# A change to a kernel

A Trainium2 kernel in raw Bass. Each change is traced through the code before it is run; then its result is given, and at the end why.

## The inputs

From the reference program:

~~~python
kernel_name = 'mk_decoder_postln_d4_seqx_r8_c1f794'
~~~

The reference program's inputs, by name, type and shape:

~~~text
x: float32 [32, 64, 256]
ctx_2048: float32 [32, 64, 256]
L0_attn_Wq: float32 [256, 256]
L0_attn_bq: float32 [256]
L0_attn_Wk: float32 [128, 256]
L0_attn_bk: float32 [128]
L0_attn_Wv: float32 [128, 256]
L0_attn_bv: float32 [128]
L0_attn_Wo: float32 [256, 256]
L0_attn_bo: float32 [256]
L0_attn_rand_matrix: float32 [8, 16]
L0_xattn_w: float32 [256]
L0_xattn_u: float32 [256]
L0_ffn_gate_w: float32 [16, 256]
L0_ffn_w_gate_up: float32 [16, 256, 352]
L0_ffn_w_down: float32 [16, 176, 256]
L0_ffn_shared_gate_up: float32 [256, 704]
L0_ffn_shared_down: float32 [352, 256]
L1_attn_W_qkvz: float32 [256, 12288]
L1_attn_W_ba: float32 [256, 64]
L1_attn_conv_w: float32 [8192, 4]
L1_attn_dt_bias: float32 [32]
L1_attn_A_log: float32 [32]
L1_attn_norm_weight: float32 [128]
L1_attn_W_out: float32 [4096, 256]
L1_xattn_Wq: float32 [256, 256]
L1_xattn_Wk: float32 [256, 256]
L1_xattn_Wv: float32 [256, 256]
L1_ffn_w1: float32 [1024, 256]
L1_ffn_b1: float32 [1024]
L1_ffn_w2: float32 [256, 1024]
L1_ffn_b2: float32 [256]
L2_attn_Wq: float32 [256, 1024]
L2_attn_Wk: float32 [256, 1024]
L2_attn_Wv: float32 [256, 2048]
L2_attn_Wg: float32 [256, 2048]
L2_attn_Ws: float32 [256, 1024]
L2_attn_Wo: float32 [2048, 256]
L2_attn_g_norm_weight: float32 [128]
L2_xattn_decay: float32 []
L2_xattn_W_in: float32 [256, 256]
L2_xattn_b_in: float32 [256]
L2_xattn_W_out: float32 [256, 256]
L2_xattn_b_out: float32 [256]
L2_xattn_gamma: float32 [256]
L2_xattn_beta: float32 [256]
L2_ffn_gate_w: float32 [64, 256]
L2_ffn_gu_w: float32 [64, 128, 256]
L2_ffn_dp_w: float32 [64, 256, 64]
L2_ffn_sh_gate_w: float32 [64, 256]
L2_ffn_sh_up_w: float32 [64, 256]
L2_ffn_sh_down_w: float32 [256, 64]
L2_ffn_sh_gate1_w: float32 [1, 256]
L3_attn_Wq: float32 [256, 256]
L3_attn_bq: float32 [256]
L3_attn_Wk: float32 [256, 256]
L3_attn_bk: float32 [256]
L3_attn_Wv: float32 [256, 256]
L3_attn_bv: float32 [256]
L3_attn_Wo: float32 [256, 256]
L3_attn_bo: float32 [256]
L3_ffn_W_router: float32 [256, 8]
L3_ffn_We_gate: float32 [8, 256, 176]
L3_ffn_We_up: float32 [8, 256, 176]
L3_ffn_We_down: float32 [8, 176, 256]
L3_ffn_Ws_gate: float32 [256, 352]
L3_ffn_Ws_up: float32 [256, 352]
L3_ffn_Ws_down: float32 [352, 256]
~~~

## The kernel

This version passes the check below. Parts that the changes do not touch are left out, as marked.

~~~python
from contextlib import ExitStack
import numpy as np
import concourse.bass as bass
from concourse import mybir
P = 128
SEQ = 64
BATCH = 32
D = 256
NTOK = BATCH * SEQ
TILES = NTOK // P
KC = D // P
BLK = 512
NBLK = NTOK // BLK
TPB = BLK // P
LN_EPS = 1e-5
F32 = mybir.dt.float32
ALU = mybir.AluOpType
# ... lines 18 to 24 stand in the diff
        self.nc, self.name, self.ctx, self.sems = nc, name, ExitStack(), []
    def __enter__(self):
        self.ctx.__enter__()
        return self
    def __exit__(self, *a):
        if self.sems and a[0] is None:
            with self.nc.Block() as block:
                @block.sync
                def _(sp):
                    for s in self.sems:
                        sp.sem_clear(s)
        return self.ctx.__exit__(*a)
    def sb(self, name, shape):
        return self.ctx.enter_context(self.nc.sbuf_tensor(f"{self.name}_{name}", list(shape), F32))
    def ps(self, name, shape):
        return self.ctx.enter_context(self.nc.psum_tensor(f"{self.name}_{name}", list(shape), F32))
    def sem(self, name):
        self.sems.append(self.ctx.enter_context(self.nc.semaphore(f"{self.name}_{name}")))
        return self.sems[-1]
class Count:
    def __init__(self, eng, sem, per=0, turn=0):
        self.eng, self.sem, self.per, self.turn, self.n = eng, sem, per, turn, 0
    def __call__(self, ins):
        self.n += 1
        ins.then_inc(self.sem, 1)
        self.eng.wait_ge(self.sem, self.turn * self.per + self.n if self.per else self.n)
    def end(self):
        assert not self.per or self.n == self.per, f"{self.sem}: {self.n} steps in a pass, not {self.per}"
def prime(eng, *sems):
    for s in sems:
        eng.sem_inc(s, 1)
# ... lines 56 to 58 left out
def rows(ap, n):
    p, m = ap.shape
    return ap.rearrange("p (o m) -> p o m", o=1).to_broadcast([p, n, m])
def cols(ap, m):
    p, n = ap.shape
    return ap.rearrange("p (n o) -> p n o", o=1).to_broadcast([p, n, m])
def dyn(i, n):
    return bass.ds(i * n, n)
def load(nc, pairs, sem):
    with nc.Block() as block:
        @block.sync
        def _(sp):
            for dst, src in pairs:
                sp.dma_start(dst, src).then_inc(sem, 16)
            sp.wait_ge(sem, 16 * len(pairs))
class Norm:
    def __init__(self, st, u=""):
# ... lines 76 to 78 left out
        self.var_ready, self.std_ready = st.sem(f"var_ready{u}"), st.sem(f"std_ready{u}")
def normalise(dve, step, N, g, signal):
# ... lines 81 to 88 left out
    dve.scalar_tensor_tensor(N.var[:, :], N.gap[:, :], 0.25, N.var[:, :], ALU.mult, ALU.add).then_inc(N.var_ready, 1)
# ... lines 90 to 101 left out
def residual_norm(nc, G, tag, out=None):
    W = TPB
    with Stage(nc, f"ln{tag}") as st:
# ... lines 105 to 108 left out
        dve_step, var_ready, std_ready, scaled, normed, turned, stored = (
            st.sem(m) for m in ("step", "var_ready", "std_ready", "scaled", "normed", "turned", "stored"))
        of = lambda g: slice(g * W, (g + 1) * W)
        with nc.Block() as block:
            @block.vector
            def _(dve):
                step = Count(dve, dve_step)
                def spread(g):
# ... lines 117 to 122 left out
                    part = lambda i: stats[:, of(g), i]
# ... lines 124 to 174 left out
                def _(pe):
                    for g in range(NBLK):
                        pe.wait_ge(normed, g + 1)
                        for c in range(KC):
                            for t in range(W):
                                last = pe.transpose(pT[g][:, c, t * P:(t + 1) * P], G.x_tok[:, g * W + t, c * P:(c + 1) * P],
                                                    G.ident[:, :])
                        last.then_inc(turned, 1)
            else:
                @block.sync
                def _(sp):
                    for g in range(NBLK):
                        sp.wait_ge(normed, g + 1)
                        sp.dma_start(out[:, of(g), :], G.x_tok[:, of(g), :]).then_inc(stored, 16)
                    sp.wait_ge(stored, NBLK * 16)
# ... lines 190 to 195 left out
        def _(pe):
            for t in range(TILES):
                for k in range(KC):
                    last = pe.matmul(pl[t // HALF_T][:, t % HALF_T, :], G.xT[:, k, t * P:(t + 1) * P], gate[:, k, :],
                                     start=(k == 0), stop=(k == KC - 1))
                if t % HALF_T == HALF_T - 1:
                    last.then_inc(made, 1)
        @block.vector
        def _(dve):
            for u in range(2):
                dve.wait_ge(made, u + 1)
                dve.tensor_copy(logits[:, u * HALF_T:(u + 1) * HALF_T, :], pl[u][:, :, :]).then_inc(taken, 1)
class Route:
    def __init__(self, st, E, top, width):
        self.E, self.top = E, top
# ... lines 211 to 213 left out
        self.shifted, self.exped = st.sem("shifted"), st.sem("exped")
def mark_best(dve, step, R, value):
    for t in range(TILES):
        last = dve.max(R.best[:, t, :], value[:, t, 0:R.E])
# ... lines 218 to 221 left out
        last = dve.match_replace(R.left[:, t, :], R.best[:, t, :], value[:, t, 0:R.E], -3.0e38)
# ... lines 223 to 233 left out
    best, cmp, tie, rank, keep, before = groups
# ... lines 235 to 254 left out
def route_wide(dve, step, R):
    E = R.E
# ... lines 257 to 264 left out
def gated_experts(nc, G, tag, d):
    W, WO = d[f"{tag}_in_w"], d[f"{tag}_out_w"]
    FT = W.shape[0]
    E = EXPERTS[tag]
    E1 = E + 1
    EW = d[f"{tag}_gate"].shape[2]
    TOP = {"f0": 4, "f2": 8, "f3": 2}[tag]
    DEEP = 3
    N = NBLK * FT
# ... lines 274 to 276 left out
        gate, combT = st.sb("gate", [P, KC, EW]), st.sb("combT", [E1, NTOK])
# ... lines 278 to 285 left out
        py = [st.ps(f"py{u}", [P, TPB, D]) for u in range(2)]
# ... lines 287 to 417 left out
                def add_y(b):
                    dve.wait_ge(y_made, b + 1)
                    x = G.x_tok[:, b * TPB:(b + 1) * TPB, :]
                    dve.tensor_tensor(x, x, py[b % 2][:, :, :], ALU.add).then_inc(y_taken, 1)
# ... lines 422 to 454 left out
def random_feature_attention(nc, G, tag, d):
# ... lines 456 to 459 left out
    HQ, HK, HD, NF = 16, 8, 16, 8
# ... lines 461 to 464 left out
        w, wo = st.sb("w", [P, KC, 2 * BLK]), st.sb("wo", [P, KC, D])
# ... lines 466 to 470 left out
        xr, sq = ring("xr", [P, NC3, BLK]), ring("sq", [P, NC3, BLK])
# ... lines 472 to 476 left out
        o, back = ring("o", [P, HQ * HD]), ring("back", [P, D])
        oT = st.sb("oT", [P, KC, P])
# ... lines 479 to 637 left out
                    dve.tensor_reduce(o[t % 2][:, :], prod[:, :, :], AX.X, ALU.add).then_inc(z["o_ready"], 1)
                def add_y(t):
                    dve.wait_ge(z["y_made"], t + 1)
                    dve.tensor_tensor(G.x_tok[:, t, :], G.x_tok[:, t, :], pY, ALU.add).then_inc(z["y_taken"], 1)
# ... lines 642 to 736 left out
        B = {m: st.sb(m, [P, BATCH, S1]) for m in names}
        no, a, e = st.sb("no", [P, BATCH, SEQ]), st.sb("a", [P, BATCH, SEQ]), st.sb("e", [P, BATCH, SEQ])
        yT = st.sb("yT", [P, KC, NTOK])
        py = st.ps("py", [P, TILES, D])
# ... lines 741 to 749 left out
            def _(sp):
                for c in range(KC):
                    if c:
                        sp.wait_ge(v_used, c)
                    sp.dma_start(vT[:, :], d["ctxT"][:, c, :]).then_inc(v_here, 16)
# ... lines 755 to 769 left out
                    step(dve.scalar_tensor_tensor(cur["a2"], prev["o"], w, cur["o"], ALU.add, ALU.subtract))
# ... lines 771 to 802 left out
            def _(pe):
                for c in range(KC):
                    pe.wait_ge(made, c + 1)
                    for t in range(TILES):
                        ins = pe.transpose(py[:, t, c * P:(c + 1) * P], yT[:, c, t * P:(t + 1) * P], G.ident[:, :])
                        if t % TPB == TPB - 1:
                            ins.then_inc(turned, 1)
# ... lines 810 to 813 left out
        w1, w2 = st.sb("w1", [P, KC * FF]), st.sb("w2", [P, FT * D])
        q1, q2 = st.sb("q1", [P, KC, FF]), st.sb("q2", [P, FT, D])
        b1, b2, ones = st.sb("b1", [P, FT]), st.sb("b2", [1, D]), st.sb("ones", [1, P])
        allp = st.sb("allp", [P, P])
        part, thr = st.sb("part", [P, 2]), st.sb("thr", [P, 2, 2])
# ... lines 819 to 821 left out
        py, psum = st.ps("py", [P, TPB, D]), st.ps("psum", [P, 2])
# ... lines 823 to 842 left out
            def _(pe):
                pe.wait_ge(parted, 1)
                pe.matmul(psum[:, :], allp[:, :], part[:, :], start=True, stop=True).then_inc(summed, 1)
# ... lines 846 to 848 left out
        y_made, y_taken = st.sem("y_made"), st.sem("y_taken")
# ... lines 850 to 905 left out
        load(nc, loads, st.sem("loaded"))
        dstep, kept, averaged, barred, b_ready = st.sem("dstep"), st.sem("kept"), st.sem("averaged"), st.sem("barred"), st.sem("b_ready")
# ... lines 908 to 914 left out
                def _(act):
                    act.activation(keep[:, :], decay[:, :], ACT.Sigmoid).then_inc(kept, 1)
# ... lines 917 to 971 left out
            def _(act):
                with act.Fori(0, NBLK) as g:
                    norm_root(act, N, g)
# ... lines 975 to 988 left out
    W, B = ([i[f"L0_attn_{n}{m}"] for m in "qkv"] for n in ("W", "b"))
# ... lines 990 to 1014 left out
    H, HD, EPS, GR, MINE = 32, 8, 1e-6, 4, 4
# ... lines 1016 to 1022 left out
        sq = [st.sb(f"sq{i}", [P, BLK]) for i in range(NS)]
# ... lines 1024 to 1072 left out
                    pool.tensor_tensor(G.x_tok[:, t, :], G.x_tok[:, t, :], o[t % 2][:, :], ALU.add).then_inc(z["y_added"], 1)
# ... lines 1074 to 1098 left out
                def keep_v(t):
                    dve.wait_ge(z["v_made"], t + 1)
                    dve.tensor_copy(v[:, t, :, 0:HD], pV[t % 2].rearrange("p (h e) -> p h e", e=HD)).then_inc(z["v_kept"], 1)
# ... lines 1102 to 1250 left out
        qT, kT = st.sb("qT", [P, KC, NTOK]), st.sb("kT", [P, KC, NTOK])
# ... lines 1252 to 1258 left out
        kx, S, E, mx, o = (ring(m, s) for m, s in (("kx", [P, KC, QUART, P]), ("S", [P, H, SEQ]), ("E", [P, H, SEQ]),
                                                   ("mx", [P, H]), ("o", [P, D])))
        rden = ring("rden", [P, 2, HH])
        ET, oT = st.sb("ET", [P, HH, P]), st.sb("oT", [P, KC, P])
# ... lines 1263 to 1325 left out
                def keep_v(t):
                    dve.wait_ge(z["v_made"], t + 1)
                    dve.tensor_tensor(v[:, t, :, 0:HD], pV[t % 2].rearrange("p (h e) -> p h e", e=HD),
                                      bv[:, :].rearrange("p (h e) -> p h e", e=HD), ALU.add).then_inc(z["v_kept"], 1)
# ... lines 1330 to 1352 left out
                    dve.tensor_tensor(s[:, :, :], s[:, :, :], cols(mx[t % 2][:, :], SEQ), ALU.subtract).then_inc(z["shifted"], 1)
# ... lines 1354 to 1368 left out
                def add_y(t):
                    dve.wait_ge(z["y_made"], t + 1)
                    dve.wait_ge(z["bo_added"], t // TPB + 1)
                    dve.tensor_tensor(G.x_tok[:, t, :], G.x_tok[:, t, :], pY[:, 0:D], ALU.add).then_inc(z["y_taken"], 1)
# ... lines 1373 to 1439 left out
                def turn_o(t):
                    pe.wait_ge(z["o_ready"], t + 1)
                    if t:
                        pe.wait_ge(z["ot_kept"], t)
                    for c in range(KC):
                        last = pe.transpose(pOT[:, c * P:(c + 1) * P], o[t % 2][:, c * P:(c + 1) * P], G.ident[:, :])
                    last.then_inc(z["o_turned"], 1)
# ... lines 1447 to 1472 left out
def feature_attention(nc, G, tag, d):
    HD, GR, QUADS, UNITS = 8, 4, 4, 8
# ... lines 1475 to 1477 left out
    with Stage(nc, tag) as st:
# ... lines 1479 to 1495 left out
        with nc.Block() as block:
# ... lines 1497 to 1510 left out
            def _(pool):
                def add_to_x(t):
                    pool.wait_ge(z["o_ready"], t + 1)
                    pool.tensor_tensor(G.x_tok[:, t, :], G.x_tok[:, t, :], o[t % 2][:, :], ALU.add).then_inc(z["y_added"], 1)
# ... lines 1515 to 1519 left out
                for t in range(TILES):
                    if t >= 2:
                        pool.wait_ge(z["attended"], (t - 1) * 2 * QUADS)
                    for c in range(KC):
                        dst = vz[t % 2][:, c, :].rearrange("p (g j q) -> p g j q", g=GR, q=WIDE)[:, :, :, 0:HD]
                        src = ctxT[:, c, t * P:(t + 1) * P].rearrange("p (g j e) -> p g j e", g=GR, j=GR)
# ... lines 1526 to 1562 left out
                    dve.tensor_tensor(o[t % 2][:, :], pO[:, 0:D], rec[:, :], ALU.mult).then_inc(z["o_ready"], 1)
# ... lines 1564 to 1578 left out
            def _(pe):
# ... lines 1580 to 1602 left out
                def both(t, k, side):
# ... lines 1604 to 1616 left out
                    last.then_inc(z["shifted"], 1)
# ... lines 1618 to 1625 left out
                def attend(t, k, out):
                    c, half = parts[k]
                    pe.wait_ge(z["exped"], 2 * (t * QUADS + k + 1))
                    if k == 0 and out is pO:
                        pe.wait_ge(z["v_ready"], (t + 1) * KC)
                        if t:
                            pe.wait_ge(z["o_ready"], t)
# ... lines 1633 to 1659 left out
MIXERS.update({"x1": rms_heads_attention, "a3": causal_attention, "x3": feature_attention})
def more_layouts(a, i):
# ... lines 1662 to 1664 left out
    both = np.concatenate([i["L1_xattn_Wk"], i["L1_xattn_Wv"]], axis=0)
    a["x1_wq"], a["x1_wk"], a["x1_wv"] = (feature_major(w) for w in (i["L1_xattn_Wq"], both[0::2], both[1::2]))
    pair = np.arange(256).reshape(-1, 2)[:, ::-1].reshape(-1)
    wq, bq, wk, bk = (i[f"L3_attn_{m}"] for m in ("Wq", "bq", "Wk", "bk"))
    for n, w in (("wq", wq), ("wqr", wq[pair]), ("wk", wk), ("wkr", wk[pair]), ("wv", i["L3_attn_Wv"]), ("wo", i["L3_attn_Wo"])):
        a[f"a3_{n}"] = feature_major(w)
    a["a3_bias"] = np.ascontiguousarray(np.stack([column(b) for b in (bq, bq[pair], bk, bk[pair])], axis=1))
# ... lines 1672 to 1683 left out
    spread[:, np.arange(P), head, :] = i["ctx_2048"].reshape(TILES, P, D)
    one_at = 8 * ((np.arange(4) + 1) % 4)
    a["x3_row_of"] = (np.arange(P)[:, None] % 32 == one_at[None, :]).astype(np.float32)
    a["x3_kone"] = np.where(a["x3_row_of"][None, :, :, None] > 0, np.float32(1.0), spread)
def slot_attention(nc, G, tag, d):
    H, DK, DV, M = 16, 64, 128, 64
# ... lines 1690 to 1947 stand in the diff
MIXERS["a2"] = slot_attention
def delta_gates(nc, G, tag, d, c_all, b_all, c_rows):
    NV = 32
    with Stage(nc, tag + "g") as st:
        w, ba = st.sb("w", [P, KC, 2 * NV]), st.sb("ba", [P, TILES, 2 * NV])
        dt, a_log, upto = st.sb("dt", [P, NV]), st.sb("a_log", [P, NV]), st.sb("upto", [P, SEQ])
# ... lines 1954 to 1956 left out
        load(nc, [(w[:, :, :], d["a1_w_ba"]), (dt[:, :], d["a1_dt"].to_broadcast([P, NV])),
                  (a_log[:, :], d["a1_a_log"].to_broadcast([P, NV])), (upto[:, :], d["upto64"])], st.sem("loaded"))
        tile_logits(nc, G, st, w, 2 * NV, ba)
        dstep, sized, exped, summed, logged, beta = (st.sem(m) for m in ("dstep", "sized", "exped", "summed", "logged", "beta"))
        g_made, c_made, c_kept, c_turned, ct_kept, c_away, c_sorted = (st.sem(m) for m in (
            "g_made", "c_made", "c_kept", "c_turned", "ct_kept", "c_away", "c_sorted"))
        pc, pt = st.ps("pc", [P, BLK]), st.ps("pt", [P, TPB, P])
        by_pass = lambda ap: ap.rearrange("p (k b) (t h) -> p (b t) k h", k=16, h=2)
        by_head = lambda ap: ap.rearrange("p t (k h) -> p t k h", h=2)
        with nc.Block() as block:
            @block.vector
            def _(dve):
                step = Count(dve, dstep)
                step(dve.tensor_tensor(x[:, :, :], ba[:, :, NV:2 * NV], rows(dt[:, :], TILES), ALU.add))
                dve.scalar_tensor_tensor(e[:, :, :], x[:, :, :], -1.0, x[:, :, :], ALU.mult, ALU.max).then_inc(sized, 1)
                dve.wait_ge(exped, 1)
# ... lines 1973 to 1976 left out
                step(dve.reciprocal(u[:, :, :], u[:, :, :]))
# ... lines 1978 to 1981 left out
                step(dve.tensor_tensor(x[:, :, :], x[:, :, :], rows(a_log[:, :], TILES), ALU.mult))
                dve.wait_ge(beta, 1)
                dve.tensor_copy(by_pass(g_all[:, :].rearrange("p (n j) -> p n j", j=2 * TPB)), by_head(x[:, :, :])).then_inc(g_made, 1)
# ... lines 1985 to 1990 left out
            def _(pe):
                pe.wait_ge(g_made, 1)
                for r in (slice(0, SEQ), slice(SEQ, P)):
# ... lines 1994 to 2010 left out
            def _(act):
                act.wait_ge(sized, 1)
                act.activation(e[:, :, :], e[:, :, :], ACT.Exp, scale=-1.0)
                act.activation(a_log[:, :], a_log[:, :], ACT.Exp).then_inc(exped, 1)
                act.wait_ge(summed, 1)
                act.activation(ln[:, :, :], u[:, :, :], ACT.Ln).then_inc(logged, 1)
                act.activation(ba[:, :, 0:NV], ba[:, :, 0:NV], ACT.Sigmoid).then_inc(beta, 1)
def gated_delta(nc, G, tag, d):
    NK, DV, TAPS = 16, 128, 4
    PROBS, SEQS = 2 * TPB, BLK // SEQ
    BLOCKS = NK * NBLK
    HALF = SEQ // 2
    EPS = 1e-6
    TURN, MERGE, BACK = 1, 8, 9
    STEPS = BLOCKS + BACK
    SLOTS, STATS = 8, 16
    with Stage(nc, tag) as st:
# ... lines 2028 to 2032 left out
        pair = lambda name, shape: [st.sb(f"{name}{u}", shape) for u in range(2)]
        w, wz, wo, cw = pair("w", [P, KC, 4 * P]), pair("wz", [P, KC, 2 * P]), pair("wo", [P, 2, D]), pair("cw", [P, 4, TAPS])
        gain, one = st.sb("gain", [P, 1]), st.sb("one", [P, 1])
# ... lines 2036 to 2041 left out
        sq = st.sb("sq", [P, BLK])
# ... lines 2043 to 2046 left out
        bk, stat, scale = st.sb("bk", [P, PROBS]), st.sb("stat", [P, PROBS]), st.sb("scale", [P, PROBS])
        N, A = st.sb("N", [P, SLOTS, PROBS, SEQ]), st.sb("A", [P, SLOTS, PROBS, SEQ])
# ... lines 2049 to 2054 left out
        M, zs = st.sb("M", [P, PROBS, SEQ]), st.sb("zs", [P, 2, BLK])
        og, osq = st.sb("og", [P, 2, BLK]), st.sb("osq", [P, 2, BLK])
        f = [st.ps(f"f{j}", [P, BLK]) for j in range(2)]
        wide, b2 = st.ps("wide", [P, 2 * BLK]), [st.ps(f"b{j}", [P, BLK]) for j in range(2)]
# ... lines 2059 to 2071 left out
        with nc.Block() as block:
            @block.sync
            def _(sp):
# ... lines 2075 to 2090 left out
                def blocks_out(n):
# ... lines 2092 to 2095 left out
                    for s in range(2):
                        for q in range(2):
                            at = b * 32 + (s * 2 + q) * PROBS
# ... lines 2099 to 2103 left out
                def blocks_in(kh):
# ... lines 2105 to 2109 left out
                    for b in range(NBLK):
                        if kh:
                            sp.wait_ge(z["m_made"], (kh - 1) * NBLK + b + 1)
                        for s in range(2):
                            for q in range(2):
                                at = b * 32 + (s * 2 + q) * PROBS
# ... lines 2116 to 2166 left out
                    pool.tensor_scalar(wo[u][:, :, :], wo[u][:, :, :], gain[:, 0:1], None, ALU.mult).then_inc(z["wo_scaled"], 1)
# ... lines 2168 to 2187 left out
                def keep_v(n):
                    act.wait_ge(z["rooted"], n + 1)
                    act.wait_ge(z["v_turned"], n + 1)
                    for t in range(TPB):
                        last = act.activation(V[:, n % SLOTS, 2 * t:2 * t + 2, :], v3(wide[:, t * D:(t + 1) * D], DV), ACT.Copy,
                                              scale=rt[:, n % STATS, 0, TPB + t:TPB + t + 1])
                    last.then_inc(z["v_kept"], 1)
                def square_o(n):
                    act.wait_ge(z["og_made"], n + 1)
                    act.activation(osq[:, :, :], og[:, :, :], ACT.Square).then_inc(z["osq_made"], 1)
                def root_o(n):
                    act.wait_ge(z["var_ready"], n + 1)
                    act.activation(stat[:, :], stat[:, :], ACT.Sqrt).then_inc(z["o_rooted"], 1)
# ... lines 2201 to 2300 left out
                    dve.tensor_tensor(four(A[:, n % SLOTS]), four(E[:, :, :]), both(kq), ALU.mult).then_inc(z["a_ready"], 1)
# ... lines 2302 to 2314 left out
                def variance(n):
                    dve.wait_ge(z["ssq_made"], n + 1)
                    step(dve.tensor_tensor(v3(stat[:, :], 2), v3(eb[:, 0:PROBS], 2), cols(ss[:, n % STATS, 1, 0:TPB], 2), ALU.mult))
                    dve.tensor_scalar(stat[:, :], stat[:, :], 1.0 / DV, EPS, ALU.mult, ALU.add).then_inc(z["var_ready"], 1)
# ... lines 2319 to 2511 left out
    qk = cw[:2 * NK * P].reshape(2, NK, P, 4)
# ... lines 2513 to 2527 left out
    G = Globals()
    with Stage(nc, "g") as st:
        G.x_tok, G.y = st.sb("x_tok", [P, TILES, D]), st.sb("y", [P, TILES, D])
        G.xT = st.sb("xT", [P, KC, NTOK])
        G.ident, G.zero = st.sb("ident", [P, P]), st.sb("zero", [P, BLK])
# ... lines 2533 to 2565 left out
    I = 176
# ... lines 2567 to 2600 left out
~~~

## The check

Each version is built for the chip and then run in the instruction-level simulator with its race detector on. The run must end, and the outputs must be finite and agree with the reference within bounds. A version can fail by a data race, a semaphore race, a deadlock, NaN or inf, wrong values, a read of memory that it has not written, or a refusal by the build. The simulator fills memory that was never written with NaN and refuses most reads of bytes that still belong to an earlier tile. The race detector takes semaphore waits and drains, with what follows from them, as order. Queue order serves between TensorE's matmuls and transposes, except in the row-tile case below; on another engine it does not order a compute instruction's write after an earlier compute instruction's read, whatever the distance. It also counts as data races, when nothing orders them, two engines on one PSUM bank and 32-partition quadrant, reads included; two matmuls from different row tiles of one tiling mode into one bank and quadrant; and two Pool instructions in which different Q7 cores both read or both write the same 16 partitions, the cores being counted from each operand's start partition. A wait on an engine's compute instruction covers its earlier compute instructions. Most reads of SBUF or PSUM bytes last written under another tensor's name are refused, padding included.

## Change 1, to the kernel above

~~~diff
--- before.py
+++ after.py
@@ -18,7 +18,7 @@
 ACT = mybir.ActivationFunctionType
 AX = mybir.AxisListType
 EXPERTS = {"f0": 16, "f2": 64, "f3": 8}
-ADDS_TO_X = {"x3", "x1", "a0", "a3", "a1", "f0", "f2", "f3"}
+ADDS_TO_X = {"a2", "x3", "x1", "a0", "a3", "a1", "f0", "f2", "f3"}
 WIDTH = {"f0": 176, "f2": 64, "f3": 176}
 class Stage:
     def __init__(self, nc, name):
@@ -1690,258 +1690,317 @@
     HP = H // 2
     PROBS = TPB * 2
     PASSES = HP * NBLK
-    FRONT_STEPS, BACK_STEPS = 6, 2
     EPS = 1e-5
     CLAMP = 32.0
     with Stage(nc, tag) as st:
-        w = st.sb("w", [P, KC, 3 * P + 4 * P])
-        wo = st.sb("wo", [P, 2, D])
-        tri, qmask, gain = st.sb("tri", [P, P]), st.sb("qmask", [P, P]), st.sb("gain", [P, DV])
-        load(nc, [(tri[:, :], d["causal_T"]), (qmask[:, :], d["causal_T_scaled"]),
-                  (gain[:, :], d["a2_gain"].to_broadcast([P, DV]))], st.sem("loaded"))
-        xt = st.sb("xt", [P, KC, BLK])
-        qT, kT, esT = st.sb("qT", [P, BLK]), st.sb("kT", [P, BLK]), st.sb("esT", [P, BLK])
-        es = st.sb("es", [P, TPB, P])
+        pair = lambda name, shape: [st.sb(f"{name}{u}", shape) for u in range(2)]
+        w, wo = pair("w", [P, KC, 7 * P]), pair("wo", [P, 2, D])
+        tri, qmask, gain = st.sb("tri", [P, P]), st.sb("qmask", [P, P]), st.sb("gain", [P, 1])
+        qT, kT, esT = st.sb("qT", [P, BLK]), st.sb("kT", [P, BLK]), pair("esT", [P, BLK])
+        es, pzT = st.sb("es", [P, TPB, P]), st.sb("pzT", [P, TPB, P])
         v, gate = st.sb("v", [P, TPB, 2 * DV]), st.sb("gate", [P, TPB, 2 * DV])
         A, B = st.sb("A", [P, PROBS, P]), st.sb("B", [P, PROBS, P])
         rz, ok = st.sb("rz", [P, PROBS, M]), st.sb("ok", [P, PROBS, M])
-        pzT, top, stat = st.sb("pzT", [P, TPB, P]), st.sb("top", [P, PROBS]), st.sb("stat", [P, PROBS])
+        top, stat = st.sb("top", [P, PROBS]), st.sb("stat", [P, PROBS])
         o, sq, oT = st.sb("o", [P, PROBS, DV]), st.sb("sq", [P, PROBS, DV]), st.sb("oT", [P, PROBS, P])
-        b0, b1, b2, b3 = (st.ps(f"b{j}", [P, BLK]) for j in range(4))
-        w0, w1 = st.ps("w0", [P, 2 * BLK]), st.ps("w1", [P, 2 * BLK])
-        names = ("w_here", "wo_here", "copied", "projected", "qk_kept", "clipped", "es_ready", "es_turned", "es_kept", "a_made",
-                 "a_ready", "ok_made", "shifted", "exped", "pz_ready", "pz_turned", "pz_kept", "v_made", "v_kept", "g_made",
-                 "gate_kept", "b_made", "b_ready", "o_made", "o_taken", "gated", "squared", "var_ready", "rooted", "o_ready",
-                 "o_turned", "ot_kept", "y_made", "done", "y_zero", "front_step", "back_step")
+        qk, vb, og = (st.ps(m, [P, 2 * BLK]) for m in ("qk", "vb", "og"))
+        b2, b3 = st.ps("b2", [P, BLK]), st.ps("b3", [P, BLK])
+        names = ("w_here0", "w_here1", "wo_here0", "wo_here1", "wo_scaled", "const_here", "s_made", "qk_made", "qk_kept", "clipped",
+                 "es_ready", "es_turned", "es_kept", "pz_ready", "pz_turned", "pz_kept", "b_made", "b_ready", "a_made", "a_ready",
+                 "z_made", "z_inverted", "ok_made", "ok_taken", "shifted", "exped", "o_made", "squared", "gated", "var_ready", "rooted",
+                 "o_ready", "o_turned", "ot_kept", "v_made", "v_kept", "g_made", "gate_kept", "y_made", "y_added", "step")
         z = {m: st.sem(m) for m in names}
         w8 = lambda ap, n: ap.rearrange("p (j n) -> p j n", n=n)
-        def passes(eng, front_only, body):
-            front_only()
-            with eng.Fori(0, PASSES - 1) as n:
-                body(n, n + 1)
-            body(PASSES - 1, None)
+        is_pass = lambda n: 0 <= n < PASSES
         with nc.Block() as block:
             @block.sync
             def _(sp):
-                with sp.Fori(0, HP) as hp:
-                    sp.wait_ge(z["g_made"], hp * NBLK + 1)
-                    sp.dma_start(w[:, :, :], d["a2_w"][dyn(hp, 1)].rearrange("o p k n -> (o p) k n")).then_inc(z["w_here"], 16)
-                    sp.wait_ge(z["y_made"], hp * NBLK + 1)
-                    sp.dma_start(wo[:, :, :], d["a2_wo"][dyn(hp, 1)].rearrange("o p k n -> (o p) k n")).then_inc(z["wo_here"], 16)
+                def fetch(hp):
+                    u = hp % 2
+                    if hp >= 2:
+                        sp.wait_ge(z["g_made"], 2 * NBLK * (hp - 1))
+                    sp.dma_start(w[u][:, :, :], d["a2_w"][hp]).then_inc(z[f"w_here{u}"], 16)
+                    if hp >= 2:
+                        sp.wait_ge(z["y_made"], NBLK * (hp - 1))
+                    sp.dma_start(wo[u][:, :, :], d["a2_wo"][hp]).then_inc(z[f"wo_here{u}"], 16)
+                fetch(0)
+                for to, src in ((tri[:, :], d["causal_T"]), (qmask[:, :], d["causal_T_scaled"]), (gain[:, :], d["a2_gain_col"])):
+                    sp.dma_start(to, src).then_inc(z["const_here"], 16)
+                for hp in range(1, HP):
+                    fetch(hp)
+            @block.gpsimd
+            def _(pool):
+                pool.wait_ge(z["const_here"], 48)
+                for hp in range(HP):
+                    pool.wait_ge(z[f"wo_here{hp % 2}"], (hp // 2 + 1) * 16)
+                    pool.tensor_scalar(wo[hp % 2][:, :, :], wo[hp % 2][:, :, :], gain[:, 0:1], None, ALU.mult).then_inc(z["wo_scaled"], 1)
             @block.scalar
             def _(act):
-                prime(act, z["ot_kept"])
-                def copy_x(m):
-                    act.wait_ge(z["g_made"], m + 1)
-                    act.copy(xt[:, :, :], G.xT[:, :, dyn(m % NBLK, BLK)]).then_inc(z["copied"], 1)
-                def keep_projected(m):
-                    act.wait_ge(z["projected"], m + 1)
-                    act.copy(qT[:, :], b0[:, :])
-                    act.copy(kT[:, :], b1[:, :]).then_inc(z["qk_kept"], 1)
+                def exp_s(m):
                     act.wait_ge(z["clipped"], m + 1)
-                    act.activation(esT[:, :], esT[:, :], ACT.Exp).then_inc(z["es_ready"], 1)
+                    act.activation(esT[m % 2][:, :], esT[m % 2][:, :], ACT.Exp).then_inc(z["es_ready"], 1)
+                def keep_qk(m):
+                    act.wait_ge(z["qk_made"], m + 1)
+                    if m:
+                        act.wait_ge(z["a_made"], m)
+                    act.copy(qT[:, :], qk[:, 0:BLK])
+                    act.copy(kT[:, :], qk[:, BLK:2 * BLK]).then_inc(z["qk_kept"], 1)
+                def keep_es(m):
                     act.wait_ge(z["es_turned"], m + 1)
-                    act.copy(es[:, :, :], w8(b3[:, :], P)).then_inc(z["es_kept"], 1)
+                    act.copy(es[:, :, :], w8(og[:, 0:BLK], P)).then_inc(z["es_kept"], 1)
+                def keep_pz(n):
+                    act.wait_ge(z["pz_turned"], n + 1)
+                    act.copy(pzT[:, :, :], w8(b3[:, :], P)).then_inc(z["pz_kept"], 1)
+                def square_o(n):
+                    act.wait_ge(z["o_made"], n + 1)
+                    act.activation(sq[:, :, :], w8(og[:, :], DV), ACT.Square).then_inc(z["squared"], 1)
+                def root_o(n):
+                    act.wait_ge(z["var_ready"], n + 1)
+                    act.activation(stat[:, :], stat[:, :], ACT.Sqrt).then_inc(z["rooted"], 1)
+                def keep_v(m):
+                    act.wait_ge(z["v_made"], m + 1)
+                    act.copy(v[:, :, :], w8(vb[:, :], 2 * DV)).then_inc(z["v_kept"], 1)
+                def keep_ot(n):
+                    act.wait_ge(z["o_turned"], n + 1)
+                    act.copy(oT[:, :, :], w8(qk[:, :], P)).then_inc(z["ot_kept"], 1)
                 def exp_ok(m):
                     act.wait_ge(z["shifted"], m + 1)
                     act.activation(ok[:, :, :], ok[:, :, :], ACT.Exp).then_inc(z["exped"], 1)
-                def keep_v(m):
-                    act.wait_ge(z["v_made"], m + 1)
-                    act.copy(v[:, :, :], w8(w0[:, :], 2 * DV)).then_inc(z["v_kept"], 1)
-                def keep_gate(m):
-                    act.wait_ge(z["g_made"], m + 2)
-                    act.activation(gate[:, :, :], w8(w1[:, :], 2 * DV), ACT.Silu).then_inc(z["gate_kept"], 1)
-                def front_only():
-                    copy_x(0)
-                    keep_projected(0)
-                    exp_ok(0)
-                    keep_v(0)
-                    keep_gate(0)
-                def body(n, m):
-                    f = m is not None
-                    if f:
-                        copy_x(m)
-                    act.wait_ge(z["pz_turned"], n + 1)
-                    act.copy(pzT[:, :, :], w8(b3[:, :], P)).then_inc(z["pz_kept"], 1)
-                    if f:
-                        keep_projected(m)
-                    act.wait_ge(z["o_made"], n + 1)
-                    act.activation(sq[:, :, :], w8(w1[:, :], DV), ACT.Square).then_inc(z["squared"], 1)
-                    act.wait_ge(z["var_ready"], n + 1)
-                    act.activation(stat[:, :], stat[:, :], ACT.Sqrt).then_inc(z["rooted"], 1)
-                    if f:
-                        keep_v(m)
-                        act.wait_ge(z["gated"], n + 1)
-                        keep_gate(m)
-                    act.wait_ge(z["o_turned"], n + 1)
-                    act.copy(oT[:, :, :], w8(w0[:, :], P)).then_inc(z["ot_kept"], 1)
-                    if f:
-                        exp_ok(m)
-                passes(act, front_only, body)
+                def silu_gate(m):
+                    act.wait_ge(z["g_made"], 2 * (m + 1))
+                    act.activation(gate[:, :, :], w8(og[:, :], 2 * DV), ACT.Silu).then_inc(z["gate_kept"], 1)
+                for k in range(PASSES + 1):
+                    new, old = k, k - 1
+                    if is_pass(new):
+                        exp_s(new)
+                        keep_qk(new)
+                        keep_es(new)
+                    if is_pass(old):
+                        keep_pz(old)
+                        square_o(old)
+                        root_o(old)
+                    if is_pass(new):
+                        keep_v(new)
+                    if is_pass(old):
+                        keep_ot(old)
+                    if is_pass(new):
+                        exp_ok(new)
+                        silu_gate(new)
             @block.vector
             def _(dve):
-                prime(dve, z["done"])
-                dve.memset(G.y[:, :, :], 0.0).then_inc(z["y_zero"], 1)
-                dve.wait_ge(z["y_zero"], 1)
+                step = Count(dve, z["step"])
                 def clip(m):
-                    dve.tensor_scalar(esT[:, :], b2[:, :], CLAMP, -CLAMP, ALU.min, ALU.max).then_inc(z["clipped"], 1)
+                    dve.wait_ge(z["s_made"], m + 1)
+                    dve.tensor_scalar(esT[m % 2][:, :], b2[:, :], CLAMP, -CLAMP, ALU.min, ALU.max).then_inc(z["clipped"], 1)
+                def mask_B(n):
+                    dve.wait_ge(z["b_made"], n + 1)
+                    dve.tensor_tensor(B[:, :, :], w8(vb[:, :], P), rows(tri[:, :], PROBS), ALU.mult).then_inc(z["b_ready"], 1)
                 def mask_A(m):
                     dve.wait_ge(z["a_made"], m + 1)
-                    dve.tensor_tensor(A[:, :, :], w8(w0[:, :], P), rows(qmask[:, :], PROBS), ALU.mult).then_inc(z["a_ready"], 1)
-                def invert_z(m, step):
+                    dve.tensor_tensor(A[:, :, :], w8(qk[:, :], P), rows(qmask[:, :], PROBS), ALU.mult).then_inc(z["a_ready"], 1)
+                def invert_z(m, part):
+                    dve.wait_ge(z["z_made"], m + 1)
+                    j = slice(part * PROBS // 2, (part + 1) * PROBS // 2)
+                    dve.reciprocal(rz[:, j, :], w8(b3[:, :], M)[:, j, :]).then_inc(z["z_inverted"], 1)
+                o4 = o[:, :, :].rearrange("p (h t) e -> p h t e", h=2)
+                def gate_o(n):
+                    dve.wait_ge(z["squared"], n + 1)
+                    if n:
+                        dve.wait_ge(z["o_turned"], n)
+                    dve.tensor_tensor(o4, w8(og[:, :], DV).rearrange("p (h t) e -> p h t e", h=2),
+                                      gate[:, :, :].rearrange("p t (h e) -> p h t e", e=DV), ALU.mult).then_inc(z["gated"], 1)
+                def variance(n):
+                    step(dve.tensor_reduce(stat[:, :], sq[:, :, :], AX.X, ALU.add))
+                    dve.tensor_scalar(stat[:, :], stat[:, :], 1.0 / DV, EPS, ALU.mult, ALU.add).then_inc(z["var_ready"], 1)
+                def scale_o(n):
+                    dve.wait_ge(z["rooted"], n + 1)
+                    step(dve.reciprocal(stat[:, :], stat[:, :]))
+                    dve.wait_ge(z["gated"], n + 1)
+                    dve.tensor_tensor(o[:, :, :], o[:, :, :], cols(stat[:, :], DV), ALU.mult).then_inc(z["o_ready"], 1)
+                def shift_ok(m):
                     dve.wait_ge(z["ok_made"], m + 1)
-                    step(dve.reciprocal(rz[:, :, :], w8(b1[:, :], M)))
-                def shift_ok(m, step):
-                    step(dve.tensor_tensor(ok[:, :, :], w8(b0[:, :], M), rz[:, :, :], ALU.mult))
+                    dve.wait_ge(z["z_inverted"], 2 * (m + 1))
+                    dve.tensor_tensor(ok[:, :, :], w8(b2[:, :], M), rz[:, :, :], ALU.mult).then_inc(z["ok_taken"], 1)
+                    dve.wait_ge(z["ok_taken"], m + 1)
                     step(dve.tensor_reduce(top[:, :], ok[:, :, :], AX.X, ALU.max))
                     dve.tensor_tensor(ok[:, :, :], ok[:, :, :], cols(top[:, :], M), ALU.subtract).then_inc(z["shifted"], 1)
-                def softmax_ok(m, step):
+                def softmax_ok(m):
                     dve.wait_ge(z["exped"], m + 1)
                     step(dve.tensor_reduce(top[:, :], ok[:, :, :], AX.X, ALU.add))
                     step(dve.reciprocal(top[:, :], top[:, :]))
                     step(dve.tensor_tensor(ok[:, :, :], ok[:, :, :], rz[:, :, :], ALU.mult))
                     dve.tensor_tensor(ok[:, :, :], ok[:, :, :], cols(top[:, :], M), ALU.mult).then_inc(z["pz_ready"], 1)
-                def front_only():
-                    step = Count(dve, z["front_step"], FRONT_STEPS, 0)
-                    dve.wait_ge(z["projected"], 1)
-                    clip(0)
-                    mask_A(0)
-                    invert_z(0, step)
-                    shift_ok(0, step)
-                    softmax_ok(0, step)
-                    step.end()
-                def body(n, m):
-                    f = m is not None
-                    step = Count(dve, z["front_step"], FRONT_STEPS, m) if f else None
-                    back = Count(dve, z["back_step"], BACK_STEPS, n)
-                    dve.wait_ge(z["b_made"], n + 1)
-                    if f:
-                        clip(m)
-                    dve.tensor_tensor(B[:, :, :], w8(w0[:, :], P), rows(tri[:, :], PROBS), ALU.mult).then_inc(z["b_ready"], 1)
-                    if f:
-                        mask_A(m)
-                    dve.wait_ge(z["squared"], n + 1)
-                    dve.tensor_tensor(o[:, :, :], w8(w1[:, :], DV), rows(gain[:, :], PROBS), ALU.mult).then_inc(z["o_taken"], 1)
-                    dve.wait_ge(z["o_taken"], n + 1)
-                    o4 = o[:, :, :].rearrange("p (h t) e -> p h t e", h=2)
-                    dve.tensor_tensor(o4, o4, gate[:, :, :].rearrange("p t (h e) -> p h t e", e=DV), ALU.mult).then_inc(z["gated"], 1)
-                    back(dve.tensor_reduce(stat[:, :], sq[:, :, :], AX.X, ALU.add))
-                    dve.tensor_scalar(stat[:, :], stat[:, :], 1.0 / DV, EPS, ALU.mult, ALU.add).then_inc(z["var_ready"], 1)
-                    if f:
-                        invert_z(m, step)
-                    dve.wait_ge(z["rooted"], n + 1)
-                    back(dve.reciprocal(stat[:, :], stat[:, :]))
-                    dve.wait_ge(z["gated"], n + 1)
-                    dve.tensor_tensor(o[:, :, :], o[:, :, :], cols(stat[:, :], DV), ALU.mult).then_inc(z["o_ready"], 1)
-                    back.end()
-                    if f:
-                        shift_ok(m, step)
-                        softmax_ok(m, step)
-                        step.end()
-                    dve.wait_ge(z["y_made"], n + 2)
-                    y = G.y[:, dyn(n % NBLK, TPB), :]
-                    dve.tensor_tensor(y, y, w8(w1[:, :], D), ALU.add).then_inc(z["done"], 1)
-                passes(dve, front_only, body)
+                def add_y(n):
+                    dve.wait_ge(z["y_made"], n + 1)
+                    y = G.x_tok[:, (n % NBLK) * TPB:(n % NBLK + 1) * TPB, :]
+                    dve.tensor_tensor(y, y, w8(vb[:, :], D), ALU.add).then_inc(z["y_added"], 1)
+                dve.wait_ge(z["const_here"], 48)
+                for k in range(PASSES + 1):
+                    new, old = k, k - 1
+                    if is_pass(old - 1):
+                        add_y(old - 1)
+                    if is_pass(new):
+                        clip(new)
+                    if is_pass(old):
+                        mask_B(old)
+                    if is_pass(new):
+                        mask_A(new)
+                        invert_z(new, 0)
+                    if is_pass(old):
+                        gate_o(old)
+                        variance(old)
+                    if is_pass(new):
+                        invert_z(new, 1)
+                    if is_pass(old):
+                        scale_o(old)
+                    if is_pass(new):
+                        shift_ok(new)
+                        softmax_ok(new)
+                add_y(PASSES - 1)
             @block.tensor
             def _(pe):
-                prime(pe, z["g_made"], z["y_made"])
-                def project(m):
-                    pe.wait_ge(z["w_here"], (m // NBLK) * 16 + 16)
-                    pe.wait_ge(z["copied"], m + 1)
-                    for j, out in enumerate((b0, b1, b2)):
-                        for k in range(KC):
-                            last = pe.matmul(out[:, :], w[:, k, j * P:(j + 1) * P], xt[:, k, :],
-                                             start=(k == 0), stop=(k == KC - 1))
-                    last.then_inc(z["projected"], 1)
+                def project(m, signal, wanted):
+                    for j, out in wanted:
+                        for c in range(KC):
+                            last = pe.matmul(out, w[(m // NBLK) % 2][:, c, j * P:(j + 1) * P],
+                                             G.xT[:, c, (m % NBLK) * BLK:(m % NBLK + 1) * BLK], start=(c == 0), stop=(c == KC - 1))
+                    last.then_inc(signal, 1)
+                def project_s(m):
+                    pe.wait_ge(z[f"w_here{(m // NBLK) % 2}"], (m // NBLK // 2 + 1) * 16)
+                    if m:
+                        pe.wait_ge(z["ok_taken"], m)
+                    project(m, z["s_made"], ((2, b2[:, :]),))
+                def project_qk(m):
+                    if m >= 2:
+                        pe.wait_ge(z["ot_kept"], m - 1)
+                    if m:
+                        pe.wait_ge(z["a_ready"], m)
+                    project(m, z["qk_made"], ((0, qk[:, 0:BLK]), (1, qk[:, BLK:2 * BLK])))
                 def turn_es(m):
                     pe.wait_ge(z["es_ready"], m + 1)
+                    if m:
+                        pe.wait_ge(z["gate_kept"], m)
                     for t in range(TPB):
-                        last = pe.transpose(b3[:, t * P:(t + 1) * P], esT[:, t * P:(t + 1) * P], G.ident[:, :])
+                        last = pe.transpose(og[:, t * P:(t + 1) * P], esT[m % 2][:, t * P:(t + 1) * P], G.ident[:, :])
                     last.then_inc(z["es_turned"], 1)
+                def turn_pz(n):
+                    pe.wait_ge(z["pz_ready"], n + 1)
+                    for t in range(TPB):
+                        last = pe.transpose(b3[:, t * P:(t + 1) * P], ok[:, 2 * t:2 * t + 2, :], G.ident[:, :])
+                    last.then_inc(z["pz_turned"], 1)
+                def make_B(n):
+                    pe.wait_ge(z["pz_kept"], n + 1)
+                    if n:
+                        pe.wait_ge(z["y_added"], n)
+                    pe.wait_ge(z["v_kept"], n + 1)
+                    for t in range(TPB):
+                        c = slice(t * P, (t + 1) * P)
+                        for h in range(2):
+                            r, j = slice(h * M, (h + 1) * M), h * TPB + t
+                            last = pe.matmul(vb[:, j * P:(j + 1) * P], esT[n % 2][r, c], pzT[r, t, :], start=True, stop=True)
+                    last.then_inc(z["b_made"], 1)
                 def make_A(m):
                     pe.wait_ge(z["qk_kept"], m + 1)
                     for t in range(TPB):
                         c = slice(t * P, (t + 1) * P)
                         for h in range(2):
                             r, j = slice(h * DK, (h + 1) * DK), h * TPB + t
-                            last = pe.matmul(w0[:, j * P:(j + 1) * P], kT[r, c], qT[r, c], start=True, stop=True)
+                            last = pe.matmul(qk[:, j * P:(j + 1) * P], kT[r, c], qT[r, c], start=True, stop=True)
                     last.then_inc(z["a_made"], 1)
+                def make_z(m):
+                    pe.wait_ge(z["es_kept"], m + 1)
+                    if m:
+                        pe.wait_ge(z["pz_kept"], m)
+                    pe.matmul(b3[:, :], tri[:, :], es[:, :, :], start=True, stop=True).then_inc(z["z_made"], 1)
                 def make_ok(m):
-                    pe.wait_ge(z["es_kept"], m + 1)
+                    pe.wait_ge(z["clipped"], m + 1)
                     pe.wait_ge(z["a_ready"], m + 1)
                     for t in range(TPB):
                         for h in range(2):
                             j = 2 * t + h
-                            pe.matmul(b0[:, j * M:(j + 1) * M], A[:, h * TPB + t, :], es[:, t, h * M:(h + 1) * M], start=True, stop=True)
-                    pe.matmul(b1[:, :], tri[:, :], es[:, :, :], start=True, stop=True).then_inc(z["ok_made"], 1)
-                def token_major(at, out, signal):
-                    for t in range(TPB):
-                        for k in range(KC):
-                            last = pe.matmul(out[:, t * 2 * DV:(t + 1) * 2 * DV], xt[:, k, t * P:(t + 1) * P],
-                                             w[:, k, at:at + 2 * DV], start=(k == 0), stop=(k == KC - 1))
-                    last.then_inc(signal, 1)
-                def front_only():
-                    project(0)
-                    turn_es(0)
-                    make_A(0)
-                    make_ok(0)
-                    token_major(3 * P, w0, z["v_made"])
-                    token_major(5 * P, w1, z["g_made"])
-                def body(n, m):
-                    f = m is not None
-                    pe.wait_ge(z["pz_ready"], n + 1)
-                    for t in range(TPB):
-                        last = pe.transpose(b3[:, t * P:(t + 1) * P], ok[:, 2 * t:2 * t + 2, :], G.ident[:, :])
-                    last.then_inc(z["pz_turned"], 1)
-                    if f:
-                        project(m)
-                    pe.wait_ge(z["pz_kept"], n + 1)
-                    pe.wait_ge(z["v_kept"], n + 1)
-                    pe.wait_ge(z["ot_kept"], n + 1)
-                    for t in range(TPB):
-                        c = slice(t * P, (t + 1) * P)
-                        for h in range(2):
-                            r, j = slice(h * M, (h + 1) * M), h * TPB + t
-                            last = pe.matmul(w0[:, j * P:(j + 1) * P], esT[r, c], pzT[r, t, :], start=True, stop=True)
-                    last.then_inc(z["b_made"], 1)
-                    if f:
-                        turn_es(m)
+                            last = pe.matmul(b2[:, j * M:(j + 1) * M], A[:, h * TPB + t, :], es[:, t, h * M:(h + 1) * M],
+                                             start=True, stop=True)
+                    last.then_inc(z["ok_made"], 1)
+                def make_o(n):
                     pe.wait_ge(z["b_ready"], n + 1)
-                    if f:
-                        make_A(m)
                     pe.wait_ge(z["gate_kept"], n + 1)
-                    pe.wait_ge(z["done"], n + 1)
+                    if is_pass(n + 1):
+                        pe.wait_ge(z["es_kept"], n + 2)
                     for j in range(PROBS):
-                        last = pe.matmul(w1[:, j * DV:(j + 1) * DV], B[:, j, :], v[:, j % TPB, (j // TPB) * DV:(j // TPB + 1) * DV],
+                        last = pe.matmul(og[:, j * DV:(j + 1) * DV], B[:, j, :], v[:, j % TPB, (j // TPB) * DV:(j // TPB + 1) * DV],
                                          start=True, stop=True)
                     last.then_inc(z["o_made"], 1)
-                    if f:
-                        make_ok(m)
-                        token_major(3 * P, w0, z["v_made"])
-                        pe.wait_ge(z["o_taken"], n + 1)
-                        token_major(5 * P, w1, z["g_made"])
-                        pe.wait_ge(z["v_kept"], m + 1)
+                def token_major(m, at, out, tiles, signal):
+                    for t in tiles:
+                        for c in range(KC):
+                            last = pe.matmul(out[:, t * 2 * DV:(t + 1) * 2 * DV],
+                                             G.xT[:, c, (m % NBLK) * BLK + t * P:(m % NBLK) * BLK + (t + 1) * P],
+                                             w[(m // NBLK) % 2][:, c, at:at + 2 * DV], start=(c == 0), stop=(c == KC - 1))
+                    last.then_inc(signal, 1)
+                def project_v(m):
+                    if m:
+                        pe.wait_ge(z["b_ready"], m)
+                        pe.wait_ge(z["o_made"], m)
+                    token_major(m, 3 * P, vb, range(TPB), z["v_made"])
+                def project_gate(m, part):
+                    pe.wait_ge(z["es_kept"], m + 1)
+                    if m:
+                        pe.wait_ge(z["gated"], m)
+                        pe.wait_ge(z["squared"], m)
+                    token_major(m, 5 * P, og, (2 * part, 2 * part + 1), z["g_made"])
+                def turn_o(n):
                     pe.wait_ge(z["o_ready"], n + 1)
+                    if is_pass(n + 1):
+                        pe.wait_ge(z["a_ready"], n + 2)
                     for j in range(PROBS):
-                        last = pe.transpose(w0[:, j * P:(j + 1) * P], o[:, j, :], G.ident[:, :])
+                        last = pe.transpose(qk[:, j * P:(j + 1) * P], o[:, j, :], G.ident[:, :])
                     last.then_inc(z["o_turned"], 1)
-                    if f:
-                        pe.wait_ge(z["gate_kept"], m + 1)
-                    pe.wait_ge(z["wo_here"], (n // NBLK) * 16 + 16)
-                    pe.wait_ge(z["ot_kept"], n + 2)
+                def make_y(n):
+                    pe.wait_ge(z["wo_scaled"], n // NBLK + 1)
+                    pe.wait_ge(z["ot_kept"], n + 1)
+                    if is_pass(n + 1):
+                        pe.wait_ge(z["v_kept"], n + 2)
+                    else:
+                        pe.wait_ge(z["b_ready"], n + 1)
                     for t in range(TPB):
                         for h in range(2):
-                            last = pe.matmul(w1[:, t * D:(t + 1) * D], oT[:, h * TPB + t, :], wo[:, h, :],
+                            last = pe.matmul(vb[:, t * D:(t + 1) * D], oT[:, h * TPB + t, :], wo[(n // NBLK) % 2][:, h, :],
                                              start=(h == 0), stop=(h == 1))
                     last.then_inc(z["y_made"], 1)
-                passes(pe, front_only, body)
+                pe.wait_ge(z["const_here"], 48)
+                for k in range(PASSES + 1):
+                    new, old = k, k - 1
+                    if is_pass(new):
+                        project_s(new)
+                        project_qk(new)
+                    if is_pass(old):
+                        turn_pz(old)
+                    if is_pass(new):
+                        turn_es(new)
+                    if is_pass(old):
+                        make_B(old)
+                    if is_pass(new):
+                        make_A(new)
+                        make_z(new)
+                    if is_pass(old):
+                        make_o(old)
+                    if is_pass(new):
+                        make_ok(new)
+                        project_v(new)
+                        project_gate(new, 0)
+                    if is_pass(old):
+                        turn_o(old)
+                    if is_pass(new):
+                        project_gate(new, 1)
+                    if is_pass(old):
+                        make_y(old)
 def slot_layouts(a, i):
     HP, DV = 8, 128
     W = {m: i[f"L2_attn_W{m}"] for m in "qkvgs"}
     cut = lambda m: np.transpose(W[m].reshape(KC, P, HP, -1), (2, 1, 0, 3))
     a["a2_w"] = np.ascontiguousarray(np.concatenate([cut(m) for m in "qksvg"], axis=3))
     a["a2_wo"] = np.ascontiguousarray(np.transpose(i["L2_attn_Wo"].reshape(HP, 2, DV, D), (0, 2, 1, 3)))
-    a["a2_gain"] = i["L2_attn_g_norm_weight"].reshape(1, DV)
+    a["a2_gain_col"] = i["L2_attn_g_norm_weight"].reshape(DV, 1)
     j, t = np.arange(P)[:, None], np.arange(P)[None, :]
     a["causal_T"] = ((j <= t) & (j // SEQ == t // SEQ)).astype(np.float32)
     a["causal_T_scaled"] = a["causal_T"] * np.float32(0.125)
~~~

### Trace

1. Hunks, in order.
- `ADDS_TO_X` gains `"a2"`: the mixer now adds into `G.x_tok`, not `G.y`.
- Allocation: `w`, `wo`, `esT` become pairs, `gain` is [P,1], `xt` goes. PSUM becomes `qk`, `vb`, `og` (2 banks each), `b2`, `b3`. A new semaphore list.
- SP: `fetch(hp)` into `w[hp%2]`, `wo[hp%2]`, plus three constant loads on `const_here`.
- Pool: scales `wo` by `gain`.
- ACT, DVE, PE: the Fori loops become Python loops over k = 0..PASSES (32), with `new`=k and `old`=k-1.
- Layout: `a2_gain_col` of shape (DV,1).

2. Space. PSUM: 3*2+2 = 8 banks, exactly full. SBUF of the stage, per partition: w 14336, wo 4096, qT/kT/esT 8192, es/pzT 4096, v/gate 8192, A/B 8192, rz/ok 4096, o/sq/oT 12288, tri/qmask 1024, about 64.5 KB in all. The printed globals add about 51.7 KB, far below 208 KiB. About 41 semaphores fit beside the few global ones.

3. Weights. Does `fetch(2)` overwrite `w[0]` too early? It waits `g_made` >= 2*4*1 = 8. `project_gate` increments twice a pass, so 8 means passes 0..3 are done, and gate part 1 is the last reader of `w` in a pass. For `wo[0]`, `y_made` >= 4 means y of passes 0..3. At hp=7 the values are 48 and 24, passes 0..23, correct for hp=5 and earlier. Both semaphores of a slot have ordered increments: the PE waited `w_here0` >= 16 before g_made 8, and Pool's wait on `wo_here0` precedes `wo_scaled`, hence y_made. `const_here` is only waited at its full 48. `w_here` for pass 8 is fetched once y_made of hp 0 (k=4) and earlier waits have passed, so SP makes no cycle.

4. Gain. Formerly o was multiplied by gain along DV; now row e of `wo` [P=DV, h, D] is. oT has e on partitions, so the product is the same. Pool works in place with a [P,1] scalar, all in SBUF, after `const_here` 48 and `wo_here`. The PE waits `wo_scaled` >= n//4+1. Legal and equal.

5. Bank `b2`. project_s(m) writes after `ok_taken` >= m; clip(m) reads after `s_made`; make_ok(m) writes after `clipped` m+1; the first op of shift_ok reads and signals `ok_taken`. For m=0 there is no prior user. Closed.

6. Bank `b3`. make_z(m) waits `pz_kept` >= m. Both halves of invert_z read before shift_ok (DVE waits `z_inverted` 2(m+1)), then `pz_ready` releases turn_pz(m). keep_pz reads, and the cycle closes.

7. Banks `qk`. Order for m=5: project_qk waits `ot_kept` >= 4 (n=0..3) and `a_ready` >= 5; keep_qk; make_A after `qk_kept` 6; mask_A; turn_o(4) after `a_ready` 6; keep_ot(4); project_qk(6) waits `ot_kept` 5. At m=1 nothing has been turned and `a_ready` >= 1 is enough. At k=32, turn_o(31) skips its extra wait, but make_ok(31) already waited `a_ready` 32, and make_y(30) waited `ot_kept` 31.
Row tiles: make_A uses rows h*64, writing j=h*4+t, so h=0 stays in the first bank and h=1 in the second. No bank takes both row tiles. make_B into `vb` has the same split.

8. Banks `vb`. project_v(m) waits `b_ready` m; make_B(n) waits `v_kept` n+1 and `y_added` n; make_y(n) waits `v_kept` n+2, or `b_ready` n+1 at the end. Does project_v(m) miss add_y(m-2)? b_ready m follows b_made m, and make_B(m-1) waited `y_added` m-1, which closes it. ACT's keep_v and DVE's mask_B or add_y never meet, since a PE write sits between them.

9. Banks `og`. turn_es(m) waits `gate_kept` m. make_o(m-1) waits `gate_kept` m and `es_kept` m+1. ACT squares first, DVE's gate_o waits `squared`, so these two reads of one bank are ordered. project_gate(m,·) waits `gated` and `squared` m, then silu waits 2(m+1). Does gate_o read a finished `gate`? squared follows o_made, which follows `gate_kept`. And silu(m) overwrites `gate` only after g_made, issued after `gated` m.

10. SBUF reuse across engines.
- esT[m%2]: clip(m) follows s_made m+1, a PE instruction later than make_B(m-2).
- es: keep_es(m) follows es_turned(m), after make_ok(m-1).
- qT/kT: explicit `a_made` m.
- A, B: a_made and b_made follow the last readers, make_ok(m-1) and make_o(n-1).
- v: `v_made` follows make_o(m-1), and `o_made` is waited as well.
- oT: o_turned(n) follows make_y(n-1).
- pzT: pz_turned(n) follows make_B(n-1).
- sq: square_o(n) follows make_o(n), whose `b_ready` n+1 follows the DVE reduce of n-1, itself stepped.

11. Same-engine DVE hazards. `o`: gate_o(n) waits `o_turned` n, scale_o waits `gated`. `stat`: the reduce(n) overwrites what scale_o(n-1) read; o_ready(n-1) is waited by turn_o(n-1), then b_made(n) is waited by DVE. `top`: pz_ready(m-1) goes through turn_pz to ok_made(m); within the pass, shifted to exped. `rz`: its last read is under `step`, and the new read waits `z_inverted`. `ok`: `ok_taken` is waited before the reduce, `step` before the subtraction.
`x_tok`: add_y(n+4) rereads what add_y(n) wrote. y_made n+5 follows make_B(n+4), which waited `y_added` n+4. Ordered.

12. Deadlock, one middle pass. PE s, qk need only old signals; exp_s and keep_qk run; turn_pz needs softmax(old), whose exp_ok(old) is in ACT's previous trip. turn_es needs silu(old), also previous. keep_es and keep_pz let make_B go; mask_B, then make_A's mask_A, z, invert 0; make_o, square, gate_o, variance, root, invert 1, scale_o. The PE meanwhile does ok, v, gate 0; turn_o gets `o_ready`; gate 1; keep_v and keep_ot release make_y. DVE's shift and ACT's exp_ok need only ok_made, already issued; silu follows. No wait points to a later item. At k=0 no old items exist; at k=32 add_y(30) opens and add_y(31) closes.

13. Values. The residual formerly took G.y; with the tag in `ADDS_TO_X` it should take `x_tok` as for the other members, though the branch's lines are left out. Only xT feeds the projections, so in-place addition to `x_tok` alters no input. All 32 passes add once. Accumulation groups in a bank run one after another, so `start` clears no open group.

14. Weighing: no fault found. The riskiest new access is the read-modify-write of `x_tok` and the reuse of `vb` by make_B; `pe.wait_ge(z["y_added"], n)` closes both. The remaining doubt is in unseen lines that use `ADDS_TO_X` or the old gain name. The forecast is a pass.

Verdict before the run: it passes the check (chance of passing: 88 in 100).

### Result

The version passed the check.

## Why change 1 passed

A near version failed with a data race:

~~~text
PsumBankConflict: PSUM bank conflict (core 0): Activation READ(a2_og) and the earlier DVE READ(a2_og) both use PSUM bank 4, partitions 0-31, and nothing orders them: the earlier instruction is DVE instruction #3579 and engine Activation is only synchronized with DVE instructions through #3576.
Prior Instruction I-28562 : DVE TensorTensor wait:S[a2_o_made]>=1 out=[dt.float32@a2_o_set:[[1024, 128], [1, 1024]]] in=[dt.float32@a2_og_set:[[1024, 128], [1, 1024]], dt.float32@a2_gate_set:[[1024, 128], [128, 2], [256, 4], [1, 128]]] op=AluOpType.mult  update:S[a2_gated]++1
[cut]
~~~

From that version to this one:

~~~diff
--- before.py
+++ after.py
@@ -1805,5 +1805,5 @@
                 o4 = o[:, :, :].rearrange("p (h t) e -> p h t e", h=2)
                 def gate_o(n):
-                    dve.wait_ge(z["o_made"], n + 1)
+                    dve.wait_ge(z["squared"], n + 1)
                     if n:
                         dve.wait_ge(z["o_turned"], n)
@@ -1811,5 +1811,4 @@
                                       gate[:, :, :].rearrange("p t (h e) -> p h t e", e=DV), ALU.mult).then_inc(z["gated"], 1)
                 def variance(n):
-                    dve.wait_ge(z["squared"], n + 1)
                     step(dve.tensor_reduce(stat[:, :], sq[:, :, :], AX.X, ALU.add))
                     dve.tensor_scalar(stat[:, :], stat[:, :], 1.0 / DV, EPS, ALU.mult, ALU.add).then_inc(z["var_ready"], 1)
~~~

The easiest place to break is the double read of `og`. After `o_made`, ACT's `square_o` and DVE's `gate_o` both read all of `og`, with no PE write between them. DVE's first wait in `gate_o`, `dve.wait_ge(z["squared"], n + 1)`, is met only by the increment on ACT's `Square`, so the two reads follow each other.

The near version waited on `o_made` there and took `squared` only in `variance`, after the gate multiply. Its message prints that multiply, `wait:S[a2_o_made]>=1`, reading `a2_og_set` and updating `a2_gated`, as the earlier DVE instruction #3579. The Activation read of `a2_og` is synchronised with DVE only through #3576. That read is likely `square_o(0)`; the excerpt prints the DVE instruction in full but not the Activation one. Both use bank 4, partitions 0-31.

The deciding rule stands in the check and the message: two engines on one bank and quadrant conflict, reads included. The PSUM page of the Trainium skill agrees, having measured ScalarE-read with VectorE-read as a collision. The later refill of `og` is guarded too: `project_gate` waits `gated` and `squared`.

On a chip. No chip run of this version is shown, and a pass in the simulator leaves that open.

The trace in hindsight. The forecast was right. Step 9 decided it: "DVE's gate_o waits `squared`". Two side claims are false. Step 3: "`w_here` for pass 8 is fetched once y_made of hp 0 (k=4)". In `fetch(2)` the `w` DMA waits only `g_made` >= 8; `y_made` >= 4 gates the `wo` DMA behind it. Step 12: "DVE's shift and ACT's exp_ok need only ok_made". `shift_ok` also waits `z_inverted` 2*(m+1), and `exp_ok` waits `shifted`; both are met without a cycle. The byte total 64512 of the items listed in step 2, the 41 semaphores and the 8 banks recount correctly. Step 13 rested on left-out lines for the `ADDS_TO_X` branch; the pass settles that doubt and the one about the gain name in step 14. Step 14 named `vb` and `x_tok` as riskiest; the near failure was in `og`.

To carry over. When a rewrite lets ScalarE and VectorE both read one PSUM bank and quadrant after the same matmul signal, check that one reader waits on the other's completion before its own read, not only before it uses the other's result.
